# A change to a kernel

A Trainium2 kernel in Tile. Each change is traced through the code before it is run; then its result is given, and at the end why.

## The inputs

The reference program's inputs, by name, type and shape:

~~~text
x: float32 [16, 64, 256]
ctx_768: float32 [16, 1024, 192]
L0_xattn_Wq: float32 [256, 256]
L0_xattn_bq: float32 [256]
L0_xattn_Wk: float32 [256, 192]
L0_xattn_bk: float32 [256]
L0_xattn_Wv: float32 [256, 192]
L0_xattn_bv: float32 [256]
L0_attn_w_qkv: float32 [256, 768]
L0_attn_ln_w: float32 [256]
L0_attn_w_proj: float32 [256, 256]
L0_ffn_gate_w: float32 [8, 256]
L0_ffn_w1: float32 [8, 256, 704]
L0_ffn_w2: float32 [8, 704, 256]
L0_ffn_w3: float32 [8, 256, 704]
L0_ffn_sw1: float32 [256, 384]
L0_ffn_sw2: float32 [384, 256]
L0_ffn_sw3: float32 [256, 384]
L1_xattn_Wq: float32 [256, 256]
L1_xattn_bq: float32 [256]
L1_xattn_Wkv: float32 [512, 192]
L1_xattn_bkv: float32 [512]
L1_xattn_Wo: float32 [256, 256]
L1_xattn_bo: float32 [256]
L1_attn_attention_mask: int32 [4, 512]
L1_attn_ln_attn_g: float32 [256]
L1_attn_ln_attn_b: float32 [256]
L1_attn_Wq: float32 [256, 256]
L1_attn_bq: float32 [256]
L1_attn_Wk: float32 [256, 256]
L1_attn_bk: float32 [256]
L1_attn_Wv: float32 [256, 256]
L1_attn_bv: float32 [256]
L1_attn_ln_conv_g: float32 [256]
L1_attn_ln_conv_b: float32 [256]
L1_attn_conv_w: float32 [256, 64, 4]
L1_attn_conv_b: float32 [256]
L1_attn_ln_boom_g: float32 [256]
L1_attn_ln_boom_b: float32 [256]
L1_attn_Wb: float32 [1024, 256]
L1_attn_bb: float32 [1024]
L1_attn_Wu: float32 [256, 1024]
L1_attn_bu: float32 [256]
L1_ffn_router_W: float32 [256, 8]
L1_ffn_router_b: float32 [8]
L1_ffn_W1: float32 [8, 256, 1024]
L1_ffn_b1: float32 [8, 1024]
L1_ffn_W2: float32 [8, 1024, 256]
L1_ffn_b2: float32 [8, 256]
L2_xattn_Wq: float32 [256, 512]
L2_xattn_Wk: float32 [192, 512]
L2_xattn_Wv: float32 [192, 512]
L2_xattn_Wo: float32 [512, 256]
L2_xattn_bo: float32 [256]
L2_attn_theta_log: float32 [128]
L2_attn_nu_log: float32 [128]
L2_attn_gamma_log: float32 [128]
L2_attn_B_re: float32 [128, 256]
L2_attn_B_im: float32 [128, 256]
L2_attn_C_re: float32 [256, 128]
L2_attn_C_im: float32 [256, 128]
L2_attn_D: float32 [256]
L2_ffn_Wg: float32 [256, 8]
L2_ffn_bg: float32 [8]
L2_ffn_W1: float32 [8, 256, 1024]
L2_ffn_W2: float32 [8, 256, 1024]
L2_ffn_W3: float32 [8, 1024, 256]
L3_xattn_Wq: float32 [256, 512]
L3_xattn_Wk: float32 [192, 512]
L3_xattn_Wv: float32 [192, 512]
L3_xattn_Wo: float32 [512, 256]
L3_xattn_bo: float32 [256]
L3_attn_in_proj_w: float32 [256, 1024]
L3_attn_conv_w: float32 [512, 1, 3]
L3_attn_conv_b: float32 [512]
L3_attn_x_proj_w: float32 [512, 544]
L3_attn_dt_proj_w: float32 [512, 512]
L3_attn_dt_proj_b: float32 [512]
L3_attn_out_proj_w: float32 [512, 256]
L3_attn_A_log: float32 [512, 16]
L3_attn_D_param: float32 [512]
L3_ffn_k0: bool [512, 1024]
L3_ffn_k1: bool [1024, 1024]
L3_ffn_k2: bool [1024, 256]
L3_ffn_s0: float32 []
L3_ffn_s1: float32 []
L3_ffn_s2: float32 []
~~~

## The kernel

This version passes the check below. Parts that the changes do not touch are left out, as marked.

~~~python
from contextlib import ExitStack, nullcontext
from types import SimpleNamespace
import numpy as np
import concourse.bass as bass
import concourse.tile as tile
from concourse import mybir
from concourse.masks import make_causal_mask, make_identity, make_upper_triangular
F32 = mybir.dt.float32
I32 = mybir.dt.int32
U8 = mybir.dt.uint8
AF = mybir.ActivationFunctionType
ALU = mybir.AluOpType
AX = mybir.AxisListType
PSUM = bass.MemoryType.PSUM
B, S, D = 16, 64, 256
T = B * S
NT = T // 128
KEYS, CD = 1024, 192
HC = CD // 2
NK = KEYS // 128
E = 8
L0_BLOCKS = 2 * T // 128 + E - 1
L1_BLOCKS = T // 128 + E - 1
CAP = 160
L2_CUTS = ((0, 128), (128, CAP - 128))
SLOTS = E * CAP + 2 * T
RING = 7296
LAYERS = (
    "L0_first", "L0_ffn", "L1_xattn", "L1_attn", "L1_ffn",
    "L2_xattn_attn", "L2_ffn", "L3",
)
CHUNK = 256
NC = T // CHUNK
class Net:
    def __init__(self, tc, a):
        self.tc, self.nc, self.a = tc, tc.nc, a
        self.flip = 0
# ... lines 38 to 43 stand in the diff
            self.nc.vector.tensor_copy(out, in_)
        else:
            self.nc.scalar.copy(out, in_)
    def mm(self, out, pairs):
        for n, (lhsT, rhs) in enumerate(pairs):
            self.nc.tensor.matmul(
                out, lhsT, rhs, start=n == 0, stop=n == len(pairs) - 1
            )
    def misc(self, shape):
        if self.halves is not None:
            return self.half_bank(self.halves, shape)
        return self.ps_misc.tile(shape, F32, tag="misc", name="misc")
    def room_t(self, shape):
        return self.lps.tile(shape, F32, tag="t", bufs=2, name="ps_t")
    def half_bank(self, tiles, shape):
        tiles.reverse()
        n = int(np.prod(shape[1:]))
        v = tiles[0][: shape[0], :n]
        return v if len(shape) == 2 else v.rearrange("p (a b) -> p a b", b=shape[2])
# ... lines 63 to 66 left out
    def col(self, name, n=0, rows=128):
        at = VEC_AT[name] + n
        return self.vecs[:rows, at : at + 1]
# ... lines 70 to 73 left out
    def pack(self, ahead=True):
# ... lines 75 to 80 left out
    def slot(self):
# ... lines 82 to 93 left out
    def load(self, name, n=None, p=128):
        src = self.a[name] if n is None else self.a[name][n]
        rows, f = src.shape
# ... lines 97 to 100 left out
    def load_row(self, name):
        src = self.a[name]
# ... lines 103 to 133 left out
        ps = self.misc([128, 2, 128])
# ... lines 135 to 139 left out
    def norm_x(self):
        self.htok = self.act.tile([128, NT, D], F32, tag="htok", name="htok")
# ... lines 142 to 147 left out
        for _ in range(2):
# ... lines 149 to 155 left out
    def fetch_ctx(self, b, tokens=True):
# ... lines 157 to 170 left out
        self.nc.vector.tensor_reduce(nmx, sc, AX.X, ALU.max, negate=True)
# ... lines 172 to 211 left out
    def L0_first(self):
        nc = self.nc
        wq, wk, wv = self.pack(ahead=False)
        self.spare_dve = True
# ... lines 216 to 220 left out
        with self.tc.manual_schedule(engines={mybir.EngineType.PE}):
            qT = self.act.tile([128, 2, T], F32, tag="htok", name="qT")
# ... lines 223 to 231 left out
            for half in range(2):
                cols = bass.ts(half, 512)
                for ch in range(2):
                    rows = HC + ch
# ... lines 236 to 242 left out
            attn = self.causal_attention(wqkv, wproj)
# ... lines 244 to 265 left out
            def by_features(on):
                ps = self.misc([128, 2, 128])
                nc.tensor.transpose(ps[:HC, 0, :], on[:, :HC], self.ident)
                nc.tensor.transpose(ps[: HC + 1, 1, :], on[:, HC:], self.ident)
# ... lines 270 to 273 left out
            def output(i, onT):
                po = self.misc([128, D])
# ... lines 276 to 278 left out
            for n in range(NT + 2):
                got = (n, *scores(n)) if n < NT else None
                attn.go()
                if tail is not None:
                    onT = by_features(tail[1])
                attn.go()
                if held is not None:
                    i, ctx, p = held
                    pT = self.keys_first(p)
                if tail is not None:
                    output(tail[0], onT)
                    attn.ready = tail[0] + 1
                attn.go()
                attn.go()
                tail = None
                if held is not None:
                    tail = i, averaged(i, ctx, pT)
                attn.go()
                attn.go()
# ... lines 298 to 318 stand in the diff
        bo = self.carve(128, D)
        self.nc.sync.dma_start(bo, self.a[f"{l}x_bo"][0].partition_broadcast(128))
        return (*got, bo, self.carve(128, 8, D), self.carve(128, 4, D))
    def fetch_cut_ctx(self, b, tokens=True):
# ... lines 323 to 327 left out
        src = self.a["ctxT"][b]
        nc.sync.dma_start(cT[:, :KEYS], src[:128])
        for kh in range(2):
            nc.sync.dma_start(cT[64 * kh : 64 * kh + 64, KEYS : KEYS + 512], src[128:, bass.ts(kh, 512)])
        if tokens:
            nc.sync.dma_start(ck[:, :, :CD], self.a["ctx"][b].rearrange("(t p) d -> p t d", p=128))
        return cT, ck
    def heads64(self, large=None, breathe=lambda place: None, finished=lambda i: None):
        nc = self.nc
        wq, wkT, wvT, wo, bo, wvo, wvo2 = self.pack()
        large = large or self.misc
        self.n_pT = 3
        qpT, hT = {}, {}
        def output_matrices():
            for g in range(2):
                ps = [large([128, 2, D]) for _ in range(2)]
                for v in range(2):
                    hp = 2 * g + v
                    for r in range(2):
                        rows = slice(64 * r, 64 * r + 64)
                        self.mm(ps[r][:, v, :], [(wvT[rows, hp, :128], wo[rows, hp, :])])
                for r in range(2):
                    to = wvo.rearrange("p (hp r) f -> p r hp f", r=2)[:, r, 2 * g : 2 * g + 2]
                    self.evict(to, ps[r])
            for g in range(2):
                ps = large([128, 2, D])
                for v in range(2):
                    hp = 2 * g + v
                    for r in range(2):
                        rows = slice(64 * r, 64 * r + 64)
# ... lines 358 to 378 left out
        def with_keys(i, n):
            qT, qp = qpT[i]
            ps = [large([128, 4, 2, S]) for _ in range(2)]
            for hp in range(4):
                for r in range(2):
                    rows = slice(64 * r, 64 * r + 64)
# ... lines 385 to 393 left out
        def scores(i, par, g, ctx, between):
            qp = qpT[i][1]
            sc = [self.lps.tile([128, KEYS], F32, tag="sc", bufs=2, name="sc") for _ in range(2)]
            for n in range(2):
                if n and between is not None:
                    with_keys(*between)
                for u in range(2):
                    h = 4 * g + 2 * u
                    for kh in range(2):
                        rows = slice(64 * kh, 64 * kh + 64) if n else slice(0, 128)
# ... lines 404 to 419 left out
        def by_features(on, onT, par, hp):
            ps = self.transposed(on)
            self.evict(onT[0][:, 2 * hp : 2 * hp + 2, par, :], ps[:, 0, :].rearrange("p (h q) -> p h q", q=S))
            for r in range(2):
                rows = slice(64 * r, 64 * r + 64)
# ... lines 425 to 433 left out
        with self.tc.manual_schedule(engines={mybir.EngineType.PE}):
# ... lines 435 to 440 left out
            steps = [(i, par, g) for i in range(NT) for par in range(2) for g in range(2)]
# ... lines 442 to 483 left out
    def pair_masks(self, pool=None):
        nc = self.nc
        pool = pool or self.lp
        of = pool.tile([8, 2, 128], I32, name="of")
        nc.gpsimd.iota(of, pattern=[[128, 2], [1, 128]], base=0, channel_multiplier=0)
        nc.vector.tensor_scalar(of, of, 4, None, ALU.logical_shift_right)
        head = pool.tile([8, 2, 128], F32, name="head")
        nc.vector.tensor_copy(head, of)
        mine = pool.tile([8, 2], F32, name="mine")
        sel = pool.tile([8, 2, 2, 128], F32, name="sel")
        for h in range(2):
            nc.vector.tensor_scalar(mine[:, h : h + 1], self.lane[:8], 2.0, float(h), ALU.mult, ALU.add)
# ... lines 496 to 499 left out
    def causal_attention(self, wqkv, wproj):
        nc = self.nc
        s = SimpleNamespace(ready=0, next=0, done=0, work=None)
        sb = self.sb
        room = []
        lw = sb.tile([128, 2, 2], F32, name="lw")
# ... lines 506 to 512 stand in the diff
                room.extend(self.pack(ahead=False))
            qs, kT, v, qks, p16, p16T = room
            qs = qs.rearrange("p c b (h q) -> p c b h q", h=2)
            os = []
            for t in range(2):
                x = self.xs[:, 2 * g + t, :]
                mv, rs = self.norm_tile(x, 1e-5)
                os.append(sb.tile([128, D], F32, tag="os", bufs=2, name="os"))
                nc.vector.tensor_scalar(os[t], x, mv[:, 0:1], rs, ALU.subtract, ALU.mult)
            yield
            hT = sb.tile([128, 2, CHUNK], F32, tag="hTs", name="hTs")
# ... lines 524 to 526 left out
            for t in range(2):
                cols = slice(t * 128, (t + 1) * 128)
                ps = self.misc([128, 2, D])
                self.mm(ps.rearrange("p a b -> p (a b)"), [(hT[:, c, cols], wqkv[:, c, :512]) for c in range(2)])
                sq = sb.tile([128, D], F32, tag="sq", bufs=2, name="sq")
# ... lines 532 to 536 left out
                nc.gpsimd.tensor_tensor(rr, ss, self.nhalf.to_broadcast([128, 2]), ALU.pow)
                for j in range(2):
                    nc.vector.tensor_scalar(qks[t][:, j, :], ps[:, j, :], rr[:, j : j + 1], None, ALU.mult)
                pv = self.misc([128, D])
# ... lines 541 to 559 left out
            for jp in range(2):
                sc = self.lps.tile([128, 2, 2, 4, S], F32, tag="sc", bufs=1, name="sc")
                for c in range(2):
                    for bl in range(4):
                        for u in range(2):
                            rows = slice(64 * jp + 32 * u, 64 * jp + 32 * u + 32)
# ... lines 566 to 569 left out
                for u in range(2):
# ... lines 571 to 580 left out
                    to = sums.rearrange("p b (c j) -> p j c b", j=4)[:, 2 * jp + u]
# ... lines 582 to 584 left out
            for jp in range(2):
# ... lines 586 to 603 left out
                for t in range(2):
                    for c in range(2):
                        for par in range(2):
                            rows = slice(64 * par, 64 * par + 64)
                            for u in range(2):
                                j = 2 * jp + u
                                n = 4 * c + j
                                nc.tensor.matmul(
                                    o[par][32 * j : 32 * j + 32, t, c, :],
                                    v[rows, t, 32 * n : 32 * n + 32], p16T[j][rows, 2 * c + t, :], start=True, stop=True,
                                )
            ps = self.misc([128, 2, 4, S])
            for c in range(2):
                self.mm(ps[:, c], [(sel[:, h, c, :], rT[:, :, 64 * h : 64 * h + 64]) for h in range(2)])
            yT = sb.tile([128, 2, 2, 2, S], F32, tag="yT", bufs=1, name="yT")
            for par in range(2):
                ym = sb.tile([128, 2, 2, S], F32, tag="ym", bufs=2, name="ym")
# ... lines 621 to 627 left out
            for t in range(2):
                po = self.misc([128, D])
                self.mm(po, [(yT[:, c, t].rearrange("p b q -> p (b q)"), wproj[:, c, :]) for c in range(2)])
                self.add_to_x(2 * g + t, po)
            if not after:
                after["htok"] = self.act.tile([128, NT, D], F32, tag="htok", name="htok")
                after["hT"] = self.act.tile([128, 2, T], F32, tag="hT", name="hT")
                self.htok, self.hT = after["htok"], after["hT"]
            for t in range(2):
                i = 2 * g + t
                mv, rs = self.norm_tile(self.xs[:, i, :], 1e-5)
# ... lines 639 to 644 stand in the diff
                cols = slice(i * 128, (i + 1) * 128)
                self.evict(self.hT[:, :, cols], self.transposed(self.htok[:, i, :]))
            yield
            ps = self.misc([128, 2, E])
# ... lines 649 to 655 stand in the diff
            if s.work is None and s.next < NC and s.ready >= 2 * s.next + 2:
                s.work = chunk(s.next)
                s.next += 1
            if s.work is not None and next(s.work, s) is s:
                s.work = None
            return s.work is not None or s.next < NC
        s.go = go
        return s
    def pack_L1_xattn(self):
        self.slot()
        return tuple(self.load(f"L1x_{n}") for n in ("WqT", "K", "V", "Wo")) + (self.load_row("L1x_bo"),)
    def L1_xattn(self):
# ... lines 668 to 711 left out
        def keys_values(b):
            cT, _ = self.fetch_cut_ctx(b, tokens=False)
# ... lines 714 to 748 left out
        def scores(b, g, sums):
# ... lines 750 to 752 left out
            for kh in range(2):
                at = bass.ts(kh, 512)
                for u in range(2):
                    j = (2 * g + u + 2 * kh) % 4
                    rows = slice(32 * j, 32 * j + 32)
# ... lines 758 to 772 left out
        def shares(sums, par, rT):
# ... lines 774 to 776 left out
            for h in range(2):
                rows = slice(64 * h, 64 * h + 64)
# ... lines 779 to 796 left out
        with self.tc.manual_schedule(engines={mybir.EngineType.PE}):
# ... lines 798 to 804 left out
            steps = [(b, g) for b in range(B) for g in range(4)]
            for k in range(len(steps) + 4):
                now, pT = None, []
                if held is not None:
                    hb, hg, p, hs = held
# ... lines 810 to 819 left out
                if k < len(steps):
                    if not b % 2 and not g and b // 2 + 2 < NT:
                        ahead = queries(b // 2 + 2)
                    if more is not None:
                        more[g]()
                    if b % 2 == 0 and g < 3 and b // 2 + 2 < NT:
                        next(ahead)
                if held is not None:
                    if not hg:
                        o = self.lps.tile([128, 2, 2, 128], F32, tag="o", bufs=1, name="o")
                    averages(hb, hg, pT, o)
                for piece in work.pop((k, "late"), ()):
                    piece()
                if held is not None and hg == 3:
                    i, par = hb // 2, hb % 2
# ... lines 835 to 837 left out
                    work[k + 1, "early"] = [lambda hs=hs, par=par, rT=rTs[i % 2]: shares(hs, par, rT)]
# ... lines 839 to 843 left out
    def gate_logits(self, w, row=None):
        ps = self.misc([128, NT, E])
        for i in range(NT):
            self.mm(
                ps[:, i, :],
                [(self.hT[:, c, i * 128 : (i + 1) * 128], w[:, c, :]) for c in range(2)]
# ... lines 850 to 889 stand in the diff
        w2 = self.lp.tile([128, 6 * D], F32, tag="wb", bufs=3, name="wb")
        self.gather_rows(w2, self.a["L0f_w2r"], self.rows[:, j : j + 1])
        return w.rearrange("p (u c f) -> p u c f", u=2, c=2), w2.rearrange("p (m f) -> p m f", f=D)
    def swiglu(self, w1, w3, w2, hidden, add, half, room):
        nc = self.nc
        sizes = [min(128, hidden - m * 128) for m in range((hidden + 127) // 128)]
        cols = bass.ts(half, 512)
        hid = self.lp.tile([128, 3, 512], F32, tag="hid", bufs=1, name="hid")
        for m, n in enumerate(sizes):
            at = slice(m * 128, m * 128 + n)
# ... lines 900 to 907 left out
        for t in range(4):
            po = self.misc([128, D])
            self.mm(po, [(hid[:n, m, t * 128 : (t + 1) * 128], w2[:n, m, :]) for m, n in enumerate(sizes)])
            add(half * 4 + t, po)
            yield
# ... lines 913 to 930 stand in the diff
            pass
        self.start_pack(self.at)
        sizes = [128] * 5 + [64]
        for j in range(L0_BLOCKS):
# ... lines 935 to 937 left out
            for m2 in range(3):
                ps = self.lps.tile([128, 2, 2, 128], F32, tag="gu", bufs=4, name="gu")
                for v in range(2):
                    m = m2 * 2 + v
# ... lines 942 to 946 left out
                for lo, v, n in ((0, 2, 128),) if m2 < 2 else ((0, 1, 128), (1, 1, 64)):
                    g = self.lp.tile([128, 2, 128], F32, tag="g1", bufs=3, name="g1")
                    nc.scalar.activation(g[:n, :v, :], ps[:n, 0, lo : lo + v, :], AF.Silu)
                    nc.vector.tensor_tensor(
                        hid[:n, m2 * 2 + lo : m2 * 2 + lo + v, :], g[:n, :v, :], ps[:n, 1, lo : lo + v, :], ALU.mult
                    )
            po = self.lps.tile([128, D], F32, tag="o", bufs=2, name="po")
            self.mm(po, [(hid[:n, m, :], w2[:n, m, :]) for m, n in enumerate(sizes)])
            self.block_out(j, po)
        for i in range(NT):
            for k in range(2):
                y = self.take_back(at[k], i)
# ... lines 959 to 1002 stand in the diff
        nc.vector.tensor_tensor(t, place, first.unsqueeze(1).to_broadcast([128, NT, E]), ALU.add)
        nc.vector.tensor_tensor(t, t, mask, ALU.mult)
        r, _ = self.over_experts(t, ALU.add, f"{name}_r")
# ... lines 1006 to 1028 stand in the diff
        return self.backs[-1]
    def rooms_back(self):
# ... lines 1031 to 1037 stand in the diff
    def block_out(self, j, po):
        yb = self.lp.tile([128, D], F32, tag="yb", bufs=3, name="yb")
        self.nc.scalar.copy(yb, po)
        self.nc.scalar.dma_start(self.ys[j * 128 : (j + 1) * 128, :], yb)
    def pack_L1_gate(self):
        self.slot()
        w, row = self.load("L1f_rW"), self.load_row("L1f_rb")
        b2 = self.carve(E, D)
        self.nc.sync.dma_start(b2, self.a["L1f_b2"])
        return w, row, b2
    def L1_block(self, j):
        w = self.lp.tile([128, 2 * 1024 + 8], F32, tag="wa", bufs=3, name="wa")
        self.gather_rows(w, self.a["L1f_W1b"], self.rows[:, j : j + 1])
        w2 = self.lp.tile([128, 8 * D], F32, tag="wb", bufs=3, name="wb")
        self.gather_rows(w2, self.a["L1f_W2r"], self.rows[:, j : j + 1])
# ... lines 1053 to 1055 left out
        )
    def L1_ffn(self):
        nc = self.nc
# ... lines 1059 to 1074 stand in the diff
            gT = self.lp.tile([E, 128], F32, tag="gT", bufs=2, name="gT")
            self.evict(gT, pg)
            po = self.misc([128, D])
            self.mm(po, [(gT, b2)])
            self.add_to_x(i, po)
        for j in range(L1_BLOCKS):
# ... lines 1081 to 1102 left out
    def pack_L2_gate(self):
        self.slot()
        return self.load("L2f_Wg"), self.load_row("L2f_bg")
    def pack_L2_expert(self, e):
        self.slot()
        return self.load("L2f_W1", e), self.load("L2f_W2", e), self.load("L2f_W3", e)
    def L2_ffn(self):
        nc = self.nc
        gw, gb = self.pack()
        self.rooms_back()
        self.norm_x()
        lg = self.gate("lg")
# ... lines 1115 to 1121 stand in the diff
        nc.vector.tensor_scalar(late, place, float(CAP), None, ALU.is_gt)
        at, back = [], []
        for k, m in enumerate(masks):
            t = self.gate("l2_t")
            nc.vector.tensor_tensor(t, late, m, ALU.mult)
            out, _ = self.over_experts(t, ALU.add, f"l2_late{k}")
            nc.vector.tensor_tensor(t, place, first.unsqueeze(1).to_broadcast([128, NT, E]), ALU.add)
            nc.vector.tensor_tensor(t, t, m, ALU.mult)
            slot, _ = self.over_experts(t, ALU.add, f"l2_slot{k}")
            inside = self.lp.tile([128, NT], F32, name=f"l2_in{k}")
            nc.vector.tensor_scalar(inside, out, -1.0, 1.0, ALU.mult, ALU.add)
            nc.vector.tensor_tensor(inside, inside, slot, ALU.mult)
            r = self.lp.tile([128, NT], F32, tag="l2_r", bufs=2, name="l2_r")
            nc.vector.scalar_tensor_tensor(r, self.token, float(E * CAP + k * T), out, ALU.add, ALU.mult)
            at.append(self.lp.tile([128, NT], I32, name=f"l2_at{k}"))
# ... lines 1137 to 1143 stand in the diff
        nc.scalar.activation(w, w, AF.Exp)
        nc.vector.tensor_tensor(w, w, both, ALU.mult)
        r, _ = self.over_experts(w, ALU.add, "g_sum")
        nc.vector.reciprocal(r, r)
        nc.vector.tensor_tensor(w, w, r.unsqueeze(2).to_broadcast([128, NT, E]), ALU.mult)
        gates = []
        for k, m in enumerate(masks):
# ... lines 1151 to 1163 stand in the diff
                self.evict(dT[:, :, s0 : s0 + n], ps[:, :, :n])
            hid = self.lp.tile([128, 8, CAP], F32, tag="hid", bufs=2, name="hid")
            for m in range(8):
                ps = self.lps.tile([128, 2, CAP], F32, tag="gu", bufs=2, name="gu")
                for u, wu in enumerate((w1, w2)):
                    self.mm(ps[:, u, :], [(wu[:, c, m * 128 : (m + 1) * 128], dT[:, c, :]) for c in range(2)])
                g = self.lp.tile([128, CAP], F32, tag="g", bufs=3, name="g")
                nc.scalar.activation(g, ps[:, 0, :], AF.Silu)
                nc.vector.tensor_tensor(hid[:, m, :], g, ps[:, 1, :], ALU.mult)
            yT = self.lp.tile([128, 2, CAP], F32, tag="yT", bufs=2, name="yT")
            ps = self.lps.tile([128, 2, CAP], F32, tag="o", bufs=2, name="po")
# ... lines 1175 to 1177 left out
            for s0, n in L2_CUTS:
                pr = self.lps.tile([128, 2, 128], F32, tag="t", bufs=2, name="pr")
                for c in range(2):
                    nc.tensor.transpose(pr[:n, c, :], yT[:, c, s0 : s0 + n], self.ident)
                yb = self.lp.tile([n, D], F32, tag=f"yb{n}", bufs=2, name="yb")
                nc.scalar.copy(yb, pr[:n].rearrange("p c f -> p (c f)"))
                nc.scalar.dma_start(self.ys[e * CAP + s0 : e * CAP + s0 + n, :], yb)
        for i in range(NT):
            for k in range(2):
                y = self.take_back(back[k], i)
                nc.vector.scalar_tensor_tensor(
                    self.xs[:, i, :], y, gates[k][:, i : i + 1], self.xs[:, i, :], ALU.mult, ALU.add
# ... lines 1190 to 1310 left out
        at = VEC_AT["L2a_logs"]
# ... lines 1312 to 1349 left out
        def flat(x):
            return x.rearrange("p b s -> p (b s)")
# ... lines 1352 to 1405 left out
        def go(place=0):
            if place == 3:
                return
            if s.work is None and s.next < NC and s.ready >= 2 * s.next + 2:
                s.work = chunk(s.next)
                s.next += 1
            if s.work is not None and next(s.work, s) is s:
                s.work = None
            return s.work is not None or s.next < NC
        def more(i):
            s.ready = i + 1
        s.go, s.more = go, more
# ... lines 1418 to 1423 left out
        got, at = [], 0
# ... lines 1425 to 1442 left out
                tc.tile_pool(name="sb_L3x", bufs=1, side="left", reuse_waits="tile") as self.lp,
# ... lines 1444 to 1459 left out
    def state_space(self):
        nc = self.nc
        N = 16
# ... lines 1463 to 1465 left out
        at = VEC_AT["L3a_A"]
# ... lines 1467 to 1560 left out
        def items(k):
            wout = w[4]
            ug = ugs[k % 2]
            bc = self.act.tile([128, 2, 4, CHUNK], F32, tag="htok", name="bc_rep")
            for n in range(2):
                for a in range(4):
                    src = self.bcs[k][N * n + 4 * a : N * n + 4 * a + 4].rearrange("g t -> (g t)")
# ... lines 1568 to 1574 left out
            for at, (c, jp) in enumerate(slots):
# ... lines 1576 to 1579 left out
                for half in range(2):
                    for j in range(2):
# ... lines 1582 to 1594 left out
                        flat = h.rearrange("p g t -> p (g t)")
# ... lines 1596 to 1627 left out
        def go(place=None):
            if s.prep is None and s.prepared < NC and s.ready >= 2 * s.prepared + 2 and s.prepared <= s.done // 2 + 1:
                s.prep = prepare(s.prepared)
            if s.prep is not None and next(s.prep, s) is s:
                s.prepared += s.prep.gi_code is prepare.__code__
                s.prep = None
            if s.work is None and s.started < s.prepared:
                s.work = items(s.started)
                s.started += 1
            self.spare_dve = s.work is not None
            s.credit = min(s.credit + s.rate, 2 * s.rate)
            while s.work is not None and s.credit >= 1:
                s.credit -= 1
                if next(s.work, s) is s:
                    s.work = None
        def more(i):
            s.ready = i + 1
        s.go, s.more = go, more
# ... lines 1646 to 1701 left out
    def constants(self, pool):
        nc = self.nc
        self.ident = pool.tile([128, 128], F32, name="ident")
        make_identity(nc, self.ident)
        self.upto = pool.tile([128, 128], F32, name="upto")
        make_upper_triangular(nc, self.upto)
        self.ones = pool.tile([128, 128], F32, name="ones")
        nc.vector.memset(self.ones, 1.0)
        self.one = self.ones[:, :1]
# ... lines 1711 to 1715 left out
        def iota(name, n, base, step):
            t = pool.tile([128, n], F32, name=name)
            nc.gpsimd.iota(
                t, pattern=[[step, n]], base=base, channel_multiplier=0, allow_small_or_imprecise_dtypes=True
            )
            return t
        self.steps = iota("steps", S, 0, 1)
        self.lane = pool.tile([128, 1], F32, name="lane")
        nc.gpsimd.iota(
            self.lane, pattern=[[0, 1]], base=0, channel_multiplier=1, allow_small_or_imprecise_dtypes=True
        )
        self.token = pool.tile([128, NT], F32, name="token")
        nc.gpsimd.iota(
# ... lines 1729 to 1734 stand in the diff
        pi = pool.tile([128, 1], I32, name="pi")
        nc.gpsimd.iota(pi, pattern=[[0, 1]], base=0, channel_multiplier=1)
        nc.vector.tensor_scalar(pi, pi, 4, 1, ALU.logical_shift_right, ALU.bitwise_and)
# ... lines 1738 to 1744 stand in the diff
    def later_steps(self, n=512):
        later = self.lp.tile([128, n], F32, name="later")
        self.nc.vector.memset(later, 1.0)
# ... lines 1748 to 1752 left out
    def run(self, layers):
        tc, nc, a = self.tc, self.nc, self.a
        plan = {
            "L0_first": (self.L0_first, [self.pack_L0_first, self.pack_L0_room]),
# ... lines 1757 to 1761 left out
            "L2_ffn": (self.L2_ffn, [self.pack_L2_gate] + [lambda e=e: self.pack_L2_expert(e) for e in range(E)]),
            "L3": (None, [lambda: self.pack_heads64("L3"), self.pack_L3_attn, self.pack_L3_ffn]),
        }
        self.packs = [p for l in layers for p in plan[l][1]]
        self.loaded, self.at, self.ctx_n = {}, 0, 0
        def layer(name):
# ... lines 1768 to 1779 stand in the diff
                if self.lps_cm is not None:
                    self.lps_close()
        with (
            tc.tile_pool(name="const", bufs=1) as const,
            tc.tile_pool(name="ring", bufs=2) as self.ring,
            tc.tile_pool(name="act", bufs=1) as self.act,
# ... lines 1786 to 1792 stand in the diff
            self.xs = const.tile([128, NT, D], F32, name="xs")
            x = a["x"].rearrange("(i p) d -> p i d", p=128)
# ... lines 1795 to 1803 left out
PI_DOWN = float(np.nextafter(np.float32(np.pi), np.float32(0)))
# ... lines 1805 to 1815 left out
def arrange(i):
    def cols(v):
        return v.reshape(-1, 128).T
    def row(v):
# ... lines 1820 to 1829 left out
    blocks = np.zeros((128, 2, 4, 128), np.float32)
    for g in range(4):
        at = slice(64 * (g % 2), 64 * (g % 2) + 64)
# ... lines 1833 to 1907 left out
~~~

## The check

Each version is built for the chip and then run in the instruction-level simulator with its race detector on. The run must end, and the outputs must be finite and agree with the reference within bounds. A version can fail by a data race, a semaphore race, a deadlock, NaN or inf, wrong values, a read of memory that it has not written, or a refusal by the build. The simulator fills memory that was never written with NaN and refuses most reads of bytes that still belong to an earlier tile. Tile gives a tile its slot at its first write; tiles of one tag take their slots in the order in which the code first writes them, while other ready work may be reordered; a deadlock over slots is found when the kernel is built.

## Change 1, to the kernel above

~~~diff
--- before.py
+++ after.py
@@ -38,6 +38,7 @@
         self.n_pT = 2
         self.spare_dve = False
         self.halves = None
+        self.sb = None
     def evict(self, out, in_):
         self.flip ^= 1
         if self.flip and not self.spare_dve:
@@ -298,21 +299,19 @@
                 attn.go()
                 held = got
                 if n == NT - 1:
-                    nc.sync.dma_start(
-                        self.hs.rearrange("(n p) d -> p n d", p=128),
-                        self.zero.unsqueeze(1).to_broadcast([128, SLOTS // 128, D]),
-                    )
+                    for n in range(E * CAP // 128):
+                        self.zeros(self.caps[n * 128 : n * 128 + 128])
             del self.ctxT[2:], self.ctx[2:]
             shared = self.swiglu(
                 *self.shared, 384, self.add_to_x, 0, lambda: self.lps.tile([128, 512], F32, tag="t", bufs=2, name="gu")
             )
-            while attn.go() and attn.done < NT // 2:
-                pass
+            while attn.done < NC - 1:
+                attn.go()
             while attn.go():
                 next(shared, None)
             for _ in shared:
                 pass
-        self.spare_dve = False
+        self.spare_dve, self.sb = False, None
     def pack_heads64(self, l):
         self.slot()
         got = [self.load(f"{l}x_{n}") for n in ("Wq", "WkT", "WvT", "Wo")]
@@ -506,7 +505,7 @@
         for c in range(2):
             nc.vector.tensor_scalar(lw[:, c, :], self.pair4, self.col("L0a_lnw", c), None, ALU.mult)
         sel, own = self.pair_masks(sb)
-        self.logits = self.act.tile([128, NT, E], F32, tag="logits", name="logits")
+        self.routed = self.route_setup(2)
         after = {}
         def chunk(g):
             if not room:
@@ -639,6 +638,7 @@
                 nc.vector.tensor_scalar(
                     self.htok[:, i, :], self.xs[:, i, :], mv[:, 0:1], rs, ALU.subtract, ALU.mult
                 )
+                nc.sync.dma_start(self.hs[i * 128 : (i + 1) * 128], self.htok[:, i, :])
             yield
             for t in range(2):
                 i = 2 * g + t
@@ -649,7 +649,7 @@
             for t in range(2):
                 cols = slice((2 * g + t) * 128, (2 * g + t + 1) * 128)
                 self.mm(ps[:, t, :], [(self.hT[:, c, cols], self.gate_w[:, c, :]) for c in range(2)])
-            nc.vector.tensor_copy(self.logits[:, 2 * g : 2 * g + 2, :], ps)
+            self.route(self.routed, ps, 2 * g)
             s.done = g + 1
             yield
         def go():
@@ -850,40 +850,85 @@
                 + ([] if row is None else [(self.ones[:1, :], row)]),
             )
         return ps
-    def gate(self, name):
-        return self.lp.tile([128, NT, E], F32, name=name)
-    def over_experts(self, x, op, name):
-        r = self.lp.tile([128, NT], F32, name=name)
+    def gate(self, name, n=NT):
+        return (self.sb or self.lp).tile([128, n, E], F32, name=name)
+    def over_experts(self, x, op, name, out=None):
+        n = x.shape[1]
+        r = (self.sb or self.lp).tile([128, n], F32, name=name) if out is None else out
         self.nc.vector.tensor_reduce(r, x, AX.X, op)
-        return r, r.unsqueeze(2).to_broadcast([128, NT, E])
+        return r, r.unsqueeze(2).to_broadcast([128, n, E])
     def gate_softmax(self, ps):
         nc = self.nc
+        n = ps.shape[1]
         _, mx = self.over_experts(ps, ALU.max, "g_mx")
-        p = self.gate("g_p")
+        p = self.gate("g_p", n)
         nc.vector.tensor_tensor(p, ps, mx, ALU.subtract)
         nc.scalar.activation(p, p, AF.Exp)
         r, _ = self.over_experts(p, ALU.add, "g_sum")
         nc.vector.reciprocal(r, r)
-        nc.vector.tensor_tensor(p, p, r.unsqueeze(2).to_broadcast([128, NT, E]), ALU.mult)
+        nc.vector.tensor_tensor(p, p, r.unsqueeze(2).to_broadcast([128, n, E]), ALU.mult)
         return p
-    def first_largest(self, x, name):
-        nc = self.nc
+    def first_largest(self, x, name, m=None):
+        nc = self.nc
+        n = x.shape[1]
         _, mx = self.over_experts(x, ALU.max, f"{name}_mx")
-        m = self.gate(f"{name}_m")
+        m = self.gate(f"{name}_m", n) if m is None else m
         nc.vector.tensor_tensor(m, x, mx, ALU.is_equal)
-        nc.vector.tensor_tensor(m, m, self.down8.unsqueeze(1).to_broadcast([128, NT, E]), ALU.mult)
+        nc.vector.tensor_tensor(m, m, self.down8.unsqueeze(1).to_broadcast([128, n, E]), ALU.mult)
         _, at = self.over_experts(m, ALU.max, f"{name}_at")
         nc.vector.tensor_tensor(m, m, at, ALU.is_equal)
         return m
-    def two_largest(self, x):
-        nc = self.nc
-        m1 = self.first_largest(x, "t1")
-        rest = self.gate("t_rest")
+    def two_largest(self, x, m1=None, m2=None):
+        nc = self.nc
+        n = x.shape[1]
+        m1 = self.first_largest(x, "t1", m1)
+        rest = self.gate("t_rest", n)
         nc.vector.scalar_tensor_tensor(rest, m1, -3e38, x, ALU.mult, ALU.add)
-        m2 = self.first_largest(rest, "t2")
-        both = self.gate("t_both")
+        m2 = self.first_largest(rest, "t2", m2)
+        both = self.gate("t_both", n)
         nc.vector.tensor_tensor(both, m1, m2, ALU.add)
         return (m1, m2), both
+    def route_setup(self, k):
+        r = SimpleNamespace(group=f"{k} {self.at}")
+        t = self.act.tile([128, 3, NT, E], F32, tag="route", name="route")
+        r.masks, r.place = [t[:, n] for n in range(k)], t[:, 2]
+        g = self.act.tile([128, 2, NT], F32, tag="route_g", name="route_g")
+        r.gates = [g[:, n] for n in range(k)]
+        at = self.act.tile([128, 2, NT], I32, tag="route_at", name="route_at")
+        r.at = [at[:, n] for n in range(k)]
+        r.seen = self.act.tile([128, E], F32, tag="route_seen", name="route_seen")
+        self.nc.vector.memset(r.seen, 0.0)
+        self.scattered = []
+        r.table = self.tables[k - 1]
+        none = (self.sb or self.lp).tile([E * T // 128, 128], F32, name="none")
+        self.nc.gpsimd.memset(none, float(T))
+        self.nc.sync.dma_start(r.table.rearrange("(n p) o -> n (p o)", p=128), none)
+        self.zeros(self.hs[T:])
+        return r
+    def route(self, r, logits, first, weighed=None):
+        nc = self.nc
+        n = logits.shape[1]
+        tiles = slice(first, first + n)
+        p = self.gate_softmax(logits)
+        masks = [m[:, tiles, :] for m in r.masks]
+        if len(masks) == 2:
+            _, both = self.two_largest(p, *masks)
+        else:
+            both = self.first_largest(p, "t1", masks[0])
+        place = r.place[:, tiles, :]
+        self.ranks(both, r.seen, place)
+        for k, m in enumerate(masks):
+            t = self.gate("s_t", n)
+            nc.vector.tensor_tensor(t, place, self.region.unsqueeze(1).to_broadcast([128, n, E]), ALU.add)
+            nc.vector.tensor_tensor(t, t, m, ALU.mult)
+            slot, _ = self.over_experts(t, ALU.add, "s_r")
+            at = r.at[k][:, tiles]
+            nc.vector.tensor_copy(at, slot)
+            self.scatter(r.table, r.at[k], tiles, r.group, lambda i: self.token[:, i : i + 1])
+        for k, m in enumerate(masks):
+            g = self.gate("g_of", n) if weighed is None else weighed
+            nc.vector.tensor_tensor(g, p, m, ALU.mult)
+            self.over_experts(g, ALU.add, "", r.gates[k][:, tiles])
     def L0_block(self, j):
         w = self.lp.tile([128, 4 * 704], F32, tag="wa", bufs=3, name="wa")
         self.gather_rows(w, self.a["L0f_w13"], self.rows[:, j : j + 1])
@@ -913,18 +958,10 @@
     def L0_ffn(self):
         nc = self.nc
         self.rooms_back()
-        p = self.gate_softmax(self.logits)
-        masks, both = self.two_largest(p)
-        self.scattered = []
-        place, count = self.ranks(both)
-        first, self.rows = self.blocks(count, L0_BLOCKS)
-        at, gates = [], []
-        for k, m in enumerate(masks):
-            at.append(self.slots_of(m, place, first, f"s{k}"))
-            self.scatter(at[k], "L0f")
-            g = self.gate("g_of")
-            nc.vector.tensor_tensor(g, p, m, ALU.mult)
-            gates.append(self.over_experts(g, ALU.add, f"g_{k}")[0])
+        r = self.routed
+        first, self.rows, self.tokens = self.blocks(r.seen, r.table, L0_BLOCKS)
+        at = [self.slots_of(m, r.place, first, f"s{k}") for k, m in enumerate(r.masks)]
+        gates = r.gates
         for _ in self.swiglu(
             *self.shared, 384, self.add_to_x, 1, lambda: self.lps.tile([128, 512], F32, tag="gu", bufs=4, name="gu")
         ):
@@ -959,44 +996,65 @@
                 nc.vector.scalar_tensor_tensor(
                     self.xs[:, i, :], y, gates[k][:, i : i + 1], self.xs[:, i, :], ALU.mult, ALU.add
                 )
-    def ranks(self, mask):
-        nc = self.nc
-        before = self.lp.tile([128, NT + 1, E], F32, name="before")
-        nc.vector.memset(before[:, 0, :], 0.0)
-        for i in range(NT):
-            nc.vector.tensor_tensor(before[:, i + 1, :], before[:, i, :], mask[:, i, :], ALU.add)
-        ps = self.misc([128, NT + 1, E])
+    def ranks(self, mask, seen, place):
+        nc = self.nc
+        n = mask.shape[1]
+        ahead = self.gate("ahead", n)
+        for i in range(n):
+            nc.vector.tensor_copy(ahead[:, i, :], seen) if not i else nc.vector.tensor_tensor(
+                ahead[:, i, :], ahead[:, i - 1, :], mask[:, i - 1, :], ALU.add
+            )
+        nc.vector.tensor_tensor(seen, ahead[:, n - 1, :], mask[:, n - 1, :], ALU.add)
+        ps = self.misc([128, n, E])
         def flat(x):
             return x.rearrange("p i e -> p (i e)")
-        self.mm(flat(ps[:, :NT, :]), [(self.upto, flat(mask)), (self.ones, flat(before[:, :NT, :]))])
-        self.mm(ps[:, NT, :], [(self.ones, before[:, NT, :])])
-        place = self.gate("place")
-        nc.vector.tensor_tensor(place, ps[:, :NT, :], mask, ALU.mult)
-        count = self.lp.tile([128, E], F32, name="count")
-        nc.vector.tensor_copy(count, ps[:, NT, :])
-        return place, count
-    def blocks(self, count, n_blocks):
-        nc = self.nc
+        self.mm(flat(ps), [(self.upto, flat(mask)), (self.ones, flat(ahead))])
+        nc.vector.tensor_tensor(place, ps, mask, ALU.mult)
+    def blocks(self, seen, table, n_blocks):
+        nc = self.nc
+        ps = self.misc([128, E])
+        self.mm(ps, [(self.ones, seen)])
         nb = self.lp.tile([128, E], F32, name="nb")
-        nc.vector.tensor_scalar(nb, count, 127.0, 1.0 / 128, ALU.add, ALU.mult)
+        nc.vector.tensor_scalar(nb, ps, 127.0, 1.0 / 128, ALU.add, ALU.mult)
         nc.vector.tensor_scalar(nb, nb, 0.49609375, 12582912.0, ALU.subtract, ALU.add)
         nc.vector.tensor_scalar(nb, nb, 12582912.0, None, ALU.subtract)
         end = self.lp.tile([128, E], F32, name="end")
         nc.vector.tensor_tensor_scan(end, self.ones[:, :E], nb, 0.0, ALU.mult, ALU.add)
-        first = self.lp.tile([128, E], F32, name="first")
-        nc.vector.tensor_tensor(first, end, nb, ALU.subtract)
-        nc.vector.tensor_scalar(first, first, 128.0, 1.0, ALU.mult, ALU.subtract)
-        past = self.lp.tile([128, n_blocks, E], F32, name="past")
+        shape = [128, n_blocks, E]
+        past = self.lp.tile(shape, F32, name="past")
         nc.vector.tensor_tensor(
-            past, self.steps[:, :n_blocks].unsqueeze(2).to_broadcast([128, n_blocks, E]),
-            end.unsqueeze(1).to_broadcast([128, n_blocks, E]), ALU.is_ge,
+            past, self.steps[:, :n_blocks].unsqueeze(2).to_broadcast(shape),
+            end.unsqueeze(1).to_broadcast(shape), ALU.is_ge,
         )
         of = self.lp.tile([128, n_blocks], F32, name="of")
         nc.vector.tensor_reduce(of, past, AX.X, ALU.add)
         nc.vector.tensor_scalar(of, of, E - 1.0, 128.0, ALU.min, ALU.mult)
         rows = self.lp.tile([128, n_blocks], I32, name="rows")
         nc.vector.tensor_scalar(rows, of, self.lane, None, ALU.add)
-        return first, rows
+        past = self.lp.tile([128, E], F32, name="past_p")
+        nc.vector.tensor_scalar(past, end, self.lane, None, ALU.is_le)
+        of = self.lp.tile([128, 1], F32, name="of_p")
+        nc.vector.tensor_reduce(of, past, AX.X, ALU.add)
+        nc.vector.tensor_scalar(of, of, E - 1.0, float(T // 128), ALU.min, ALU.mult)
+        nc.vector.tensor_tensor(past, past, end, ALU.mult)
+        at = self.lp.tile([128, 1], F32, name="at_p")
+        nc.vector.tensor_reduce(at, past, AX.X, ALU.max)
+        nc.vector.tensor_scalar(at, at, -1.0, self.lane, ALU.mult, ALU.add)
+        nc.vector.tensor_scalar(at, at, T // 128 - 1.0, of, ALU.min, ALU.add)
+        row = self.lp.tile([128, 1], I32, name="row_p")
+        nc.vector.tensor_copy(row, at)
+        who = self.lp.tile([n_blocks, 128], F32, name="who")
+        self.behind_scatters(
+            self.gather_rows(who, table.rearrange("(n p) o -> n (p o)", p=128), row[:n_blocks])
+        )
+        ps = self.misc([128, n_blocks])
+        nc.tensor.transpose(ps, who, self.ident[:n_blocks, :n_blocks])
+        tokens = self.lp.tile([128, n_blocks], I32, name="tokens")
+        nc.vector.tensor_copy(tokens, ps)
+        first = self.lp.tile([128, E], F32, name="first")
+        nc.vector.tensor_tensor(first, end, nb, ALU.subtract)
+        nc.vector.tensor_scalar(first, first, 128.0, 1.0, ALU.mult, ALU.subtract)
+        return first, rows, tokens
     def slots_of(self, mask, place, first, name):
         nc = self.nc
         t = self.gate(f"{name}_t")
@@ -1006,23 +1064,27 @@
         at = self.lp.tile([128, NT], I32, name=f"{name}_at32")
         nc.vector.tensor_copy(at, r)
         return at
-    def scatter(self, at, group):
-        for i in range(NT):
+    def scatter(self, to, at, tiles, group, what):
+        for i in range(NT)[tiles]:
             ins = self.nc.gpsimd.indirect_dma_start(
-                self.hs, bass.IndirectOffsetOnAxis(ap=at[:, i : i + 1], axis=0), self.htok[:, i, :], None
+                to, bass.IndirectOffsetOnAxis(ap=at[:, i : i + 1], axis=0), what(i), None
             )
             self.tc.declare_no_dep(ins.ins, group=group, reason="slots apart")
             self.tc.add_to_no_dep_group(group, ins.ins)
             self.scattered.append(ins.ins.name)
-    def read_slots(self, out, rows):
-        ins = self.nc.sync.dma_start(out, self.hs[rows, :])
+    def behind_scatters(self, ins):
         for name in self.scattered:
             self.tc.add_manual_dep(
                 ins.ins, name, mybir.DependencyInfo(mybir.DependencyClass.Sync, mybir.DependencyReason.DATA),
                 reason="slots",
             )
+    def zeros(self, to):
+        n = to.shape[0]
+        self.nc.sync.dma_start(
+            to.rearrange("p (a s) -> p a s", s=S), self.zero[:n].unsqueeze(1).to_broadcast([n, D // S, S])
+        )
     def gather_rows(self, out, src, at):
-        self.nc.gpsimd.indirect_dma_start(out, None, src, bass.IndirectOffsetOnAxis(ap=at, axis=0))
+        return self.nc.gpsimd.indirect_dma_start(out, None, src, bass.IndirectOffsetOnAxis(ap=at, axis=0))
     def take_back(self, at, i):
         self.backs.append(self.backs.pop(0))
         self.gather_rows(self.backs[-1], self.ys, at[:, i : i + 1])
@@ -1031,7 +1093,7 @@
         self.backs = [self.lp.tile([128, D], F32, name=f"back{n}") for n in range(3)]
     def block_tokens(self, j):
         hb = self.lp.tile([128, D], F32, tag="hb", bufs=3, name="hb")
-        self.read_slots(hb, slice(j * 128, (j + 1) * 128))
+        self.gather_rows(hb, self.hs, self.tokens[:, j : j + 1])
         dT = self.lp.tile([128, 2, 128], F32, tag="dT", bufs=2, name="dT")
         self.evict(dT, self.transposed(hb))
         return dT
@@ -1059,16 +1121,14 @@
         rw, rb, b2 = self.pack()
         self.rooms_back()
         self.norm_x()
-        p = self.gate_softmax(self.gate_logits(rw, rb))
-        mask = self.first_largest(p, "t1")
-        self.scattered = []
-        place, count = self.ranks(mask)
-        first, self.rows = self.blocks(count, L1_BLOCKS)
-        at = self.slots_of(mask, place, first, "s1")
-        self.scatter(at, "L1f")
+        r = self.route_setup(1)
+        for i in range(NT):
+            nc.sync.dma_start(self.hs[i * 128 : (i + 1) * 128], self.htok[:, i, :])
         gates = self.gate("gates")
-        nc.vector.tensor_tensor(gates, p, mask, ALU.mult)
-        g, _ = self.over_experts(gates, ALU.add, "g_top")
+        self.route(r, self.gate_logits(rw, rb), 0, gates)
+        first, self.rows, self.tokens = self.blocks(r.seen, r.table, L1_BLOCKS)
+        at = self.slots_of(r.masks[0], r.place, first, "s1")
+        g = r.gates[0]
         for i in range(NT):
             pg = self.misc([E, 128])
             nc.tensor.transpose(pg, gates[:, i, :], self.ident)
@@ -1115,7 +1175,10 @@
         nc.vector.tensor_copy(lg, self.gate_logits(gw, gb))
         masks, both = self.two_largest(lg)
         self.scattered = []
-        place, _ = self.ranks(both)
+        place = self.gate("place")
+        seen = self.lp.tile([128, E], F32, name="seen")
+        nc.vector.memset(seen, 0.0)
+        self.ranks(both, seen, place)
         first = self.lp.tile([128, E], F32, name="first")
         nc.vector.tensor_scalar(first, self.steps[:, :E], float(CAP), 1.0, ALU.mult, ALU.subtract)
         late = self.gate("late")
@@ -1137,7 +1200,7 @@
             nc.vector.tensor_tensor(at[k], r, inside, ALU.add)
             back.append(self.lp.tile([128, NT], I32, name=f"l2_back{k}"))
             nc.vector.scalar_tensor_tensor(back[k], out, float(E * CAP), inside, ALU.mult, ALU.add)
-            self.scatter(at[k], "L2f")
+            self.scatter(self.caps, at[k], slice(0, NT), "L2f", lambda i: self.htok[:, i, :])
         _, mx = self.over_experts(lg, ALU.max, "g_mx")
         w = self.gate("g_w")
         nc.vector.tensor_tensor(w, lg, mx, ALU.subtract)
@@ -1151,13 +1214,13 @@
             t = self.gate("l2_t")
             nc.vector.tensor_tensor(t, w, m, ALU.mult)
             gates.append(self.over_experts(t, ALU.add, f"g_{k}")[0])
-        nc.sync.dma_start(self.ys[E * CAP : E * CAP + 128, :], self.zero)
+        self.zeros(self.ys[E * CAP : E * CAP + 128])
         for e in range(E):
             w1, w2, w3 = self.pack()
             dT = self.lp.tile([128, 2, CAP], F32, tag="dT", bufs=2, name="dT")
             for s0, n in L2_CUTS:
                 hb = self.lp.tile([n, D], F32, tag=f"hb{n}", bufs=2, name="hb")
-                self.read_slots(hb, slice(e * CAP + s0, e * CAP + s0 + n))
+                self.behind_scatters(nc.sync.dma_start(hb, self.caps[e * CAP + s0 : e * CAP + s0 + n, :]))
                 ps = self.misc([128, 2, 128])
                 for c in range(2):
                     nc.tensor.transpose(ps[:, c, :n], hb[:, c * 128 : (c + 1) * 128], self.ident[:n, :n])
@@ -1729,6 +1792,7 @@
             self.token, pattern=[[128, NT]], base=0, channel_multiplier=1, allow_small_or_imprecise_dtypes=True
         )
         self.down8 = iota("down8", E, E, -1)
+        self.region = iota("region", E, -1, T)
         self.inv_s = pool.tile([128, S], F32, name="inv_s")
         nc.vector.tensor_scalar(self.inv_s, self.steps, 1.0, None, ALU.add)
         nc.vector.reciprocal(self.inv_s, self.inv_s)
@@ -1738,7 +1802,7 @@
         self.pair4 = pool.tile([128, 2], F32, name="pair4")
         nc.vector.tensor_scalar(self.pair4[:, 1:2], pi, 0.25, None, ALU.mult)
         nc.vector.tensor_scalar(self.pair4[:, 0:1], pi, -0.25, 0.25, ALU.mult, ALU.add)
-        self.zero = pool.tile([128, D], F32, name="zero")
+        self.zero = pool.tile([128, S], F32, name="zero")
         nc.vector.memset(self.zero, 0.0)
         self.vecs = pool.tile([128, VEC_N], F32, name="vecs")
         nc.sync.dma_start(self.vecs, self.a["vecs"])
@@ -1768,12 +1832,13 @@
             side = "left" if "xattn" in name or name == "L0_first" else "right"
             with (
                 tc.tile_pool(name=f"sb2_{name}", bufs=1, side="right", reuse_waits="tile")
-                if name == "L0_first" else nullcontext() as self.sb,
+                if name == "L0_first" else nullcontext() as sb,
                 tc.tile_pool(name=f"sb_{name}", bufs=1, side=side, reuse_waits="tile") as self.lp,
                 tc.tile_pool(
                     name=f"psm_{name}", bufs=3 if name == "L1_xattn" else 2, space=PSUM, reuse_waits="tile"
                 ) as self.ps_misc,
             ):
+                self.sb = sb
                 self.lps_cm = tc.tile_pool(name=f"ps_{name}", bufs=1, space=PSUM, reuse_waits="tile")
                 self.lps = self.lps_cm.__enter__()
                 plan[name][0]()
@@ -1786,7 +1851,9 @@
             tc.tile_pool(name="small", bufs=4) as self.small,
             tc.tile_pool(name="hbm", bufs=1, space=bass.MemoryType.DRAM) as hbm,
         ):
-            self.hs = hbm.tile([SLOTS, D], F32, name="hs")
+            self.hs = hbm.tile([T + 1, D], F32, name="hs")
+            self.tables = [hbm.tile([E * T, 1], F32, name=f"table{n}") for n in range(2)]
+            self.caps = hbm.tile([SLOTS, D], F32, name="caps")
             self.ys = hbm.tile([L0_BLOCKS * 128, D], F32, name="ys")
             self.dus = [hbm.tile([512, 2, CHUNK], F32, name=f"dus{k}") for k in range(NC)]
             self.bcs = [hbm.tile([32, CHUNK], F32, name=f"bcs{k}") for k in range(NC)]
~~~

### Trace

1. Diff in order:
   - `__init__`: `self.sb = None`.
   - L0_first: ten `self.zeros` DMAs into `caps` replace one zero fill of `hs`; the loops that drain `attn` change; `self.sb` is cleared at the end.
   - `causal_attention`: `route_setup(2)` replaces `logits`. Each chunk writes its `htok` tiles to `hs` and calls `route`.
   - Gate helpers take a width n and optional outputs.
   - `route_setup`/`route`: act tags `route`, `route_g`, `route_at`, `route_seen`; a table fill; scatters of token numbers.
   - L0_ffn and L1_ffn use `r`.
   - `ranks` carries `seen`; `blocks` gathers `who`, transposes it and makes `tokens`.
   - `scatter`, `behind_scatters`, `zeros` and `gather_rows` are reshaped; `block_tokens` gathers from `hs`.
   - L2: `caps` replaces `hs`.
   - Constants: `region` is added, `zero` shrinks to [128, 64].
   - `run`: `sb` binding, DRAM tiles `hs` [1025, 256], two tables [8192, 1], `caps` [3328, 256].

2. Shadowed n. Inside `for n in range(NT + 2)` the new `for n in range(E * CAP // 128)` leaves n = 9. It is the last statement of the body and the outer iterator sets n to 8 next. The range gives 1280 // 128 = 10 fills, rows 0..1279. L2 reads at most row 7*160 + 159 = 1279. Rows 1280..3327 receive late tokens only and no printed line reads them.

3. `zeros` shapes. For `hs[T:]`, `to` is [1, 256], viewed [1, 4, 64]; the source is `zero[:1]` broadcast to [1, 4, 64]. For 128 rows it is [128, 4, 64]. Both printed users of the old width, L0_first and `ys`, are converted.

4. Place arithmetic. In chunk 0, `seen` = 0, so `ahead[0]` = 0 and `ahead[1]` = mask 0; `seen` becomes mask 0 + mask 1. `upto` gives the inclusive rank inside a tile and `ones` sums `ahead` over all partitions. Chunk 1 starts from the per-partition sum of tiles 0 and 1; chunk 3 ends with all eight. `place` is 1-based and zero outside the mask. `region` is -1, 1023, ..., 7167, so expert 0 rank 1 goes to slot 0, and expert 7 rank 1024 to 7167 + 1024 = 8191, the last row. Outside the mask the term is multiplied to 0. Two masks of one token name different experts, so slots are distinct.

5. Block arithmetic, tried with `end` = 2, 2, 5, ... . Lane 0: nothing is past, `of` = 0, `at` = 0, row 0. Lane 3: experts 0 and 1 are past, `of` = 2*8 = 16, largest past end 2, local 1, row 17, which is block 1 of expert 2. A lane beyond `end[7]`: `of` = min(8, 7)*8 = 56, local capped at 7, row at most 63. The view has 8192/128 = 64 rows. Such a surplus block may repeat real tokens of expert 7, but its `ys` rows are outside every slot from `slots_of`. In bounds and harmless.

6. Are table entries that no token reached defined? `none` is [64, 128] filled with 1024.0 and copied over all 8192 entries. Row 1024 of `hs` is zeroed by `self.zeros(self.hs[T:])`. Index 1024 is legal in 1025 rows, and padding reads zeros.

7. Ordering of scatters against the table fill. The scatters are exempt from one another by `declare_no_dep`; the fill is outside the group, so the first scatter waits for it. Could the second scatter lose that wait? It is likely issued from GpSimd after the first, whose wait sits on the issuing sequencer; the Trainium skill's page "DMA: Bandwidth & Descriptors" says semaphore waits happen there before dispatch. The fill has likely landed by then. The same reasoning serves the ten `caps` fills.

8. Ordering of the `who` gather. It runs on the same queue as the scatters, and the same page says two DMAs on one queue are not ordered as to writes. `self.behind_scatters(self.gather_rows(who, ...))` adds a Sync edge from every name in `self.scattered`: 16 in L0, 8 in L1. `gather_rows` now returns the instruction, so `ins.ins` exists. `route_setup` resets the list before the first scatter, and L2 keeps its own reset. Closed by the explicit edges.

9. Are `hs` reads ordered after their writes? The eight `htok` copies and the zero row are ordinary tracked writes, with no exemption. The gather names all of `hs`, as `take_back` names all of `ys`. L1 rewrites rows 0..1023 after the L0 gathers; tracked as write after read. Nothing here needs the scatter list, since scatters no longer touch `hs`.

10. Operands. `gate_softmax(ps)` has one PSUM tensor input in the reduce and one in the subtract; `tensor_tensor(place, ps, mask)` has one. GpSimd's new `memset` gets `none`, in SBUF. The transpose takes [23, 128] with a 23x23 identity to [128, 23]; in L1, [15, 128]. `tokens` converts exact integers. `flat(mask)` on `masks[0]` in L1 is contiguous, 64 elements.

11. PSUM `misc`, two slots. In a chunk, the logits `ps` is last read by the subtract that makes `p`. `ranks` takes one more, then frees it at `place`. In `blocks`, one for counts and one for `who`. No cycle in these; PE order is matmul, DVE, matmul.

12. SBUF names at one slot: `s_t`, `s_r`, `g_of` recur for k = 0 and 1, each read before the next first write. `p` lives to the gates and is not renamed meanwhile. The `route` tags are first written again in L1_ffn, after L0_ffn's last use in the code.

13. `self.sb`. It is the pool in L0_first, None in the other layers that `layer` runs, through `nullcontext()`, and cleared at L0_first's end. `blocks` uses `lp` and runs only in the ffn layers. `causal_attention` reads `sb = self.sb` while it is set.

14. Drain loops. `while attn.done < NC - 1: attn.go()` runs until done = 3, with ready = 8, so every chunk can start: finite. Chunk 3 then alternates with `shared`, half 0, which reads `hT` columns 0..511 from chunks 0 and 1 and adds to tiles 0..3, while chunk 3 uses 6 and 7. Previously done had to reach 4, so there was nearly no alternation. Could chunk 3 hold both "t" slots across a yield while swiglu wants "t", with PE in code order? That would be a cycle if only a later PE instruction freed them. The allocation of `o` and its surrounding yields are left out. The printed pieces do not show such a hold; swiglu's `po` from `misc` is consumed by `add` before its yield.

15. Space. `zero` gives back 768 bytes; act grows by 768 + 64 + 64 + 32 - 256 = 672. The `sb` pool gains 512 bytes for `none` and about a dozen tiles of 16 to 64 bytes. The total cannot be formed from the printed lines.

16. Weighing. Indices, initial fills and dependencies agree. The riskiest new access is the `who` gather behind same-queue scatters, closed by `self.behind_scatters(...)`. The residual doubts are the PSUM slots under the new alternation and the unseen SBUF total. A pass is expected.

Verdict before the run: it passes the check (chance of passing: 75 in 100).

### Result

The version passed the check.

## Why change 1 passed

A near version was refused by the build:

~~~text
ValueError: Not enough space for pool "sb_L3x" with 45 kb per partition, max_allocated=0 in MemoryType.SB. There was 44.375 kb per partition left
  Pool allocated at kernel.py:1496
  line 1961, in kernel: nc = program(arrays)
  line 1956, in program: Net(tc, a).run(layers)
  line 1838, in run: tc.tile_pool(name="const", bufs=1) as const,
~~~

From that version to this one (the hunks that bear on the fault; 11 others are left out):

~~~diff
--- before.py
+++ after.py
@@ -300,9 +300,6 @@
                 held = got
                 if n == NT - 1:
-                    nc.sync.dma_start(
-                        self.caps[: E * CAP].rearrange("(n p) d -> p n d", p=128),
-                        self.zero.unsqueeze(1).to_broadcast([128, E * CAP // 128, D]),
-                    )
-                    nc.sync.dma_start(self.hs[E * T :], self.zero[:1])
+                    for n in range(E * CAP // 128):
+                        self.zeros(self.caps[n * 128 : n * 128 + 128])
             del self.ctxT[2:], self.ctx[2:]
             shared = self.swiglu(
@@ -1076,4 +1079,9 @@
                 reason="slots",
             )
+    def zeros(self, to):
+        n = to.shape[0]
+        self.nc.sync.dma_start(
+            to.rearrange("p (a s) -> p a s", s=S), self.zero[:n].unsqueeze(1).to_broadcast([n, D // S, S])
+        )
     def gather_rows(self, out, src, at):
         return self.nc.gpsimd.indirect_dma_start(out, None, src, bass.IndirectOffsetOnAxis(ap=at, axis=0))
@@ -1205,5 +1215,5 @@
             nc.vector.tensor_tensor(t, w, m, ALU.mult)
             gates.append(self.over_experts(t, ALU.add, f"g_{k}")[0])
-        nc.sync.dma_start(self.ys[E * CAP : E * CAP + 128, :], self.zero)
+        self.zeros(self.ys[E * CAP : E * CAP + 128])
         for e in range(E):
             w1, w2, w3 = self.pack()
@@ -1793,5 +1803,5 @@
         nc.vector.tensor_scalar(self.pair4[:, 1:2], pi, 0.25, None, ALU.mult)
         nc.vector.tensor_scalar(self.pair4[:, 0:1], pi, -0.25, 0.25, ALU.mult, ALU.add)
-        self.zero = pool.tile([128, D], F32, name="zero")
+        self.zero = pool.tile([128, S], F32, name="zero")
         nc.vector.memset(self.zero, 0.0)
         self.vecs = pool.tile([128, VEC_N], F32, name="vecs")
~~~

The place that could most easily have broken is SBUF space. The near version's message gives the rule: pool `sb_L3x` wants 45 kb per partition and 44.375 kb is left, 0.625 kb or 640 bytes short.

In the hunks printed between the two versions the long-lived `const` pool changes in one line: `self.zero` goes from `[128, D]` to `[128, S]`, 1024 to 256 bytes. That returns 768 bytes, leaving 45.125 kb: a fit with 128 bytes spare by this sum. No run prints the passing version's figure.

The users of the narrow tile hold because `zeros` broadcasts it: `[n, 64]` is read as `[n, D // S, S]`, which is `[n, 4, 64]`. The ten `caps` fills and the `ys` fill all go through it.

Against the kernel before the change, `const` and `act` gain `route` 768, `route_g` 64, `route_at` 64, `route_seen` 32 and `region` 32 bytes, 960 in all. They lose `logits` 256 and 768 from `zero`, a net fall of 64 bytes. With the wide `zero` they would have grown by 704. By the same sum the earlier kernel had 45.0625 kb left, so it had only 64 bytes spare. If the near version held the same new tiles, which the left-out hunks do not show, its growth of 704 bytes less those 64 gives exactly the 640 bytes it was short.

On a chip. No chip run of this version is shown, and a pass in the simulator leaves that open.

The trace in hindsight. The forecast was right. Steps 4 to 9 carried it, with the arithmetic and the dependency edges. Step 15 had both halves of the deciding sum, "gives back 768 bytes" and 672 for `act`, but left out the 32 bytes of `region` and never netted them to 64 bytes less.

Step 15 is loose in "about a dozen tiles of 16 to 64 bytes": the `over_experts` tiles are `[128, 2]` in F32, 8 bytes of data each, padded to 32. Step 7 rested on a guess about how `declare_no_dep` treats the fill; step 14 rested on left-out yields. The pass settles, for the simulator and build, the doubts over PSUM slots and SBUF total.

To carry over. When a change adds tiles to pools that stay open for the whole kernel, net the bytes added against those removed, small constants included, because a later layer's pool may have well under 1 kb to spare. When a shared constant is narrowed to pay for them, check that each reader broadcasts it back to full width.
